# A change to a kernel

A Trainium2 kernel in raw Bass. Each change is traced through the code before it is run; then its result is given, and at the end why.

## The inputs

From the reference program:

~~~python
kernel_name = 'mk_gnn_resnorm_d4_gnn_r32_3d069d'
~~~

The reference program's inputs, by name, type and shape:

~~~text
x: float32 [3125, 96]
src: int32 [103125]
dst: int32 [103125]
edge_type_8: int32 [103125]
L0_gnn_gamma: float32 [11]
L1_gnn_qW: float32 [96, 96]
L1_gnn_kW: float32 [96, 96]
L1_gnn_vW: float32 [96, 96]
L2_gnn_weights: float32 [2, 8, 8, 12, 12]
L2_gnn_loop_w: float32 [2, 96, 96]
L2_gnn_bias: float32 [2, 96]
L3_gnn_W0: float32 [2, 96, 96]
L3_gnn_b0: float32 [2, 96]
L3_gnn_W1: float32 [2, 96, 96]
L3_gnn_b1: float32 [2, 96]
L3_gnn_W2: float32 [2, 192, 96]
L3_gnn_b2: float32 [2, 96]
~~~

## The kernel

This version passes the check below. Parts that the changes do not touch are left out, as marked.

~~~python
import math
from contextlib import ExitStack
import concourse.bass as bass
from concourse import mybir
F32 = mybir.dt.float32
F16 = mybir.dt.float16
BF16 = mybir.dt.bfloat16
I32 = mybir.dt.int32
U16 = mybir.dt.uint16
I16 = mybir.dt.int16
ALU = mybir.AluOpType
ACT = mybir.ActivationFunctionType
AX_X = mybir.AxisListType.X
P = 128
N = 3125
D = 96
NT = -(-N // P)
NP = NT * P
LAST = N - (NT - 1) * P
E = 103125
GCH = 13
NCH = -(-E // (P * GCH)) * GCH
HP = P // 2
NHALF = 2 * NCH
GROW = NCH // GCH
QROW = NHALF // GCH
STEPS = 10
# ... lines 28 to 35 stand in the diff
H = 4
DH = D // H
HW = 32
R = 8
NB = 8
SUB = D // NB
QB = 400
NQB = NP // QB
# ... lines 44 to 50 left out
SLOTS = 3
# ... lines 52 to 54 left out
class Chain:
    def __init__(self, eng, sem):
        self.eng, self.sem, self.n = eng, sem, 0
    def __call__(self, ins):
        self.n += 1
        ins.then_inc(self.sem, 1)
        self.eng.wait_ge(self.sem, self.n)
        return self.n
def gnn_kernel(nc, a, out):
    with ExitStack() as top:
        def new_sb(ctx):
            return lambda name, shape, dt: ctx.enter_context(nc.sbuf_tensor(name, shape, dt))
        in_use = []
        def sem(name):
            in_use.append(nc.alloc_semaphore(name=name))
            return in_use[-1]
# ... lines 71 to 74 left out
        sb = new_sb(top)
# ... lines 76 to 79 left out
        table_dram = nc.dram_tensor("table_dram", [R * NP, 2 * D], F16, kind="Internal").ap()
        x = sb("x", [P, NT, D], F32)
        ident = sb("ident", [P, P], F32)
        NR = 4
        dacc = sb("dacc", [P, NT, NR], F32)
# ... lines 85 to 87 left out
        gather_tab = sb("gather_tab", [1, NT, 2], I32)
        flat = sb("flat", [P, NP], F32)
        HW2 = R * D // 2
        wqk = sb("wqk", [P, 2 * D], F32)
        w_qk = [wqk[0:D, k * D:(k + 1) * D] for k in range(2)]
# ... lines 93 to 95 left out
        qk_scale = sb("scale", [P, 2], F32)
        negs = sb("negs", [P, 1], F32)
        ct_ctx = ExitStack()
        ct = ct_ctx.enter_context(nc.sbuf_tensor("ct", [P, NT, NT, P], F16))
        l0_ctx = ExitStack()
        sb = new_sb(l0_ctx)
# ... lines 102 to 121 stand in the diff
        xone = sb("xone", [1, 1], F32)
        some = wqk[:, 64:64 + NT]
        deg = wqk[:, 89:89 + NT]
        identh = wqk[:, 0:64].bitcast(F16)
        with ExitStack() as ph:
            sb = new_sb(ph)
            s_in = sem("setup_in")
            s_pool = sem("setup_pool")
            s_dve = sem("setup_dve")
            s_pe = sem("setup_pe")
            s_tab = sem("setup_tab")
            words = lambda t, n: ct[0:QROW, t:t + 2, :, :].rearrange("p a s d -> p (a s d)").bitcast(F32)[:, 0:n]
            dst_cm = words(4, GCH * HP).bitcast(I32).rearrange("r (c p) -> r c p", p=HP)
            src_em, dst_em, typ_em = (ct[:, t:t + 1, :, :].rearrange("p a s d -> p (a s d)").bitcast(I32)[:, 0:NCH] for t in (6, 7, 8))
# ... lines 136 to 155 stand in the diff
                    e.dma_start(dst_em[:], a["dst_em"]).then_inc(s_dst, 16)
                    e.dma_start(src_em[:], a["src_em"]).then_inc(s_src, 16)
                    e.dma_start(typ_em, a["typ_em"]).then_inc(s_typ, 16)
                    e.dma_start(dst_cm, a["dst_cm"].rearrange("r c p -> (r c p)").rearrange("(q c p) -> q c p", c=GCH, p=HP)).then_inc(s_in, 16)
                    e.wait_ge(s_in, 16)
                    e.dma_start(x[:], a["x_pt"]).then_inc(s_x_in, 16)
                    e.dma_start(gam[:], a["gamma"].partition_broadcast(P)).then_inc(s_x_in, 16)
                    e.wait_ge(s_edge, 1)
                    e.wait_ge(s_pool, MARGINS)
                    late = NCHP + NCH
                    e.dma_start(edge_col[0:HP, NCHP:late], edge_col[HP:P, 0:NCH]).then_inc(s_shift, 16)
                    e.dma_start(edge_col[HP:P, NCHP:late - 1], edge_col[0:HP, 1:NCH]).then_inc(s_shift, 16)
                    e.dma_start(edge_sv[0:HP, NCHP:late, :].rearrange("p c k -> p (c k)"),
                                edge_sv[HP:P, 0:NCH, :].rearrange("p c k -> p (c k)")).then_inc(s_shift, 16)
                    e.dma_start(edge_sv[HP:P, NCHP:late - 1, :].rearrange("p c k -> p (c k)"),
                                edge_sv[0:HP, 1:NCH, :].rearrange("p c k -> p (c k)")).then_inc(s_shift, 16)
                    e.wait_ge(s_tab, 1)
                    e.dma_start(tile_tab[:], mi[:, :]).then_inc(s_in, 16)
                    e.wait_ge(s_in, 32)
                    e.wait_ge(s_x_in, 32)
                    e.wait_ge(s_shift, 64)
# ... lines 177 to 191 stand in the diff
                                      base=0, pattern=[[-1, P]], channel_multiplier=1))
                    c(e.tensor_copy(identh[:], ident[:]))
                    c(e.memset(padrow[:], 1.0))
                    c(e.affine_select(out=padrow[:], in_=padrow[:], compare_op=ALU.is_ge, fill=0.0,
                                      base=-N, pattern=[[P, NT]], channel_multiplier=1))
                @block.vector
                def _(e):
# ... lines 199 to 209 stand in the diff
                    c(e.tensor_copy(edge_sv[:, 0:NCH, 0], src_em[:]))
                    e.wait_ge(s_typ, 16)
                    e.tensor_scalar(edge_sv[:, 0:NCH, 1].bitcast(I16), typ_em, float(1 << 11), float(15 << 10), ALU.mult, ALU.add).then_inc(s_edge, 1)
                    e.wait_ge(s_in, 16)
# ... lines 214 to 229 stand in the diff
                    e.wait_ge(s_pe, 1)
                    c(e.tensor_reduce(mb[:, 0, :], turned[:, 0, :, 0:QROW], AX_X, ALU.max))
                    e.wait_ge(s_x_in, 32)
                    largest(0)
# ... lines 234 to 256 stand in the diff
                @block.tensor
# ... lines 258 to 265 stand in the diff
            c(e.tensor_scalar(power, bound, 2.0 ** -60, None, ALU.max))
            c(e.tensor_scalar(power.bitcast(I32), power.bitcast(I32), 0x7F800000, None, ALU.bitwise_and))
            c(e.tensor_scalar(scale.bitcast(I32), power.bitcast(I32), -1.0, float((254 + 14) << 23), ALU.mult, ALU.add))
        def load_relations(e, of, s_load):
            for g in range(NB):
                r0 = g * SUB
                for b in range(2):
                    e.dma_start(bd[r0:r0 + SUB, b, 0:HW2].rearrange("i (r c) -> i r c", c=D)[:, :, r0:r0 + SUB],
                                a["weights"][of, b * R // 2:(b + 1) * R // 2, g, :, :].rearrange("r i o -> i r o")).then_inc(s_load, 16)
            e.dma_start(bd[0:D, 0, HW2:], a["loop_w"][of]).then_inc(s_load, 16)
            e.dma_start(bd[D:D + 1, 0, HW2:], a["bias"][of:of + 1, :]).then_inc(s_load, 16)
        LOADS = 2 * NB + 2
        def load(e, ap, least, most):
            return nc.values_load(ap, engines=[e.engine], min_val=least, max_val=most,
# ... lines 280 to 286 stand in the diff
            sb = new_sb(ph)
            s_sel = sem("cnt_sel")
            s_code = sem("cnt_code")
# ... lines 290 to 295 stand in the diff
            s_row_out = sem("cnt_row_out")
            s_ct_out = sem("cnt_ct_out")
            s_stored = [sem(f"cnt_stored{k}") for k in range(2)]
            s_zero = sem("cnt_zero")
            s_prep, s_xt, s_xone, s_xall, s_xread, s_gtab, s_gtab_in = (
# ... lines 301 to 321 stand in the diff
                    e.reg_mov(r, 0)
                return regs
# ... lines 324 to 330 stand in the diff
                        for w in range(WPT):
# ... lines 332 to 354 stand in the diff
                            k = w % 2
                            e.reg_mov(free, past)
                            e.reg_mov(past, n)
# ... lines 358 to 372 stand in the diff
                        ts = PARTS[i]
                        e.wait_ge(s_turn_out, NR * ts.stop + 2)
                        c(e.tensor_reduce(deg[:, ts], dacc[:, ts, :], AX_X, ALU.add))
                        c(e.tensor_scalar(dinv[:, ts], deg[:, ts], 1.0, None, ALU.max))
                        c(e.tensor_scalar(some[:, ts], deg[:, ts], 1.0, None, ALU.min))
                        e.reciprocal(rdeg[:, ts], dinv[:, ts]).then_inc(s_sq, 1)
                    def rows_scaled(i):
# ... lines 380 to 382 left out
                        c(e.scalar_tensor_tensor(val[:, ts, :], x[:, ts, :], scale[:, 0:1],
                                                 dinv[:, ts].unsqueeze(2).to_broadcast([P, ts.stop - ts.start, D]), ALU.mult, ALU.mult))
                    def rows_split(i):
                        ts = PARTS[i]
                        c(e.tensor_copy(u[0][:, ts, 0, :], val[:, ts, :]))
                        c(e.tensor_tensor(u[0][:, ts, 1, :], val[:, ts, :], u[0][:, ts, 0, :], ALU.subtract))
                    with e.Fori(0, NT - 1) as t:
# ... lines 390 to 395 left out
                    e.wait_ge(s_used, e.snap(n) + 1)
# ... lines 397 to 402 left out
                    c(e.tensor_scalar(gc[:, 1:2], gc[:, 1:2], ROUND_UP, None, ALU.add))
                    c(e.tensor_scalar(gc[:, 1:2], gc[:, 1:2], -ROUND_UP, float(SLOTS), ALU.add, ALU.max))
                    c(e.tensor_copy(gi[:, 1:2], gc[:, 1:2]))
                    c(e.tensor_scalar(gc[:, 1:2], gc[:, 1:2], -float(GG), float(NCHG), ALU.mult, ALU.add))
                    c(e.tensor_scalar(gc[:, 0:1], gc[:, 0:1], gc[:, 1:2], None, ALU.min))
                    e.tensor_copy(gi[:, 0:1], gc[:, 0:1]).then_inc(s_gtab, 1)
# ... lines 409 to 414 left out
                def _(e):
                    e.sem_inc(s_used, 1)
                    e.wait_ge(s_zero, 1)
                    n = e.alloc_register("cnt_pe_done")
                    e.reg_mov(n, 0)
                    def window(t, w, groups, first):
                        b, k = w % RING, w % 2
                        before = max(v for v in range(w - WPT, w) if v % WPT % RING == b)
                        if first and w == 2:
                            e.wait_ge(s_xread, 1)
# ... lines 425 to 442 stand in the diff
                            e.wait_ge(s_out, t * WPT + WPT)
                        for s in range(*rounds[q]):
                            mm = e.transpose(turn[q % 2][:, s - rounds[q][0], :],
                                             ct[:, bass.ds(t, 1), s, :].rearrange("p o d -> p (o d)"), identh[:])
                        mm.then_inc(s_turn, 1)
                    def tile(t, first):
                        groups = groups_of(e, t)
                        for w in range(WPT):
                            window(t, w, groups, first)
                            if not first and w in turned_after:
                                turn_round(t - 1, turned_after[w])
                    e.sem_inc(s_turn_out, 2)
                    e.transpose(counts[0:1, 2, 0:P], xpart[:, 5:6], ident[:]).then_inc(s_xt, 1)
                    e.wait_ge(s_xone, 1)
                    e.matmul(codes[:, 2, 0:1], ones[:], xone[:], start=True, stop=True).then_inc(s_xall, 1)
                    tile(0, True)
                    with e.Fori(1, NT) as t:
                        tile(t, False)
                    for q in range(NR):
                        turn_round(NT - 1, q)
                @block.scalar
# ... lines 464 to 486 stand in the diff
                        e.wait_ge(s_turn, t * NR + (q + 1))
                        a0, a1 = rounds[q]
# ... lines 489 to 501 stand in the diff
                    tile(1, False, True)
                    with e.Fori(2, NT - 1) as t:
                        tile(t, False, False)
                    def root(i):
                        e.wait_ge(s_sq, i + 1)
# ... lines 507 to 513 stand in the diff
                            root(1)
                    root(2)
                @block.sync
                def _(e):
                    def tile(t, first):
                        for q in range(NQ):
                            if q == NQ - 1 and not first:
                                row(t - 1)
                            e.wait_ge(s_out, t * WPT + 2 * (q + 1))
                            e.dma_start(code_dram[bass.ds(t, 1), :, q, :, :].rearrange("o p s d -> (o p) (s d)"),
                                        stage[:, q % 2, :, :].rearrange("p s d -> p (s d)")).then_inc(s_stored[q % 2], 16)
                        e.dma_start(ct_dram[bass.ds(t, 1), :, :].rearrange("o p n -> (o p) n"),
                                    ct[:, bass.ds(t, 1), :, :].rearrange("p o s d -> p (o s d)")).then_inc(s_ct_out, 16)
                    def row(t):
                        e.wait_ge(s_turn_out, t * NR + (NR + 2))
                        e.dma_start(c_dram[bass.ds(t, 1), :, :].rearrange("o p n -> (o p) n"), crow).then_inc(s_row_out, 16)
                    tile(0, True)
                    with e.Fori(1, NT) as t:
# ... lines 532 to 538 left out
        def fill_and_load(e_block, name, dest, s_one, clear, load, more=None):
            @e_block.gpsimd
            def _(e):
                for k, tensor in enumerate(clear):
                    e.memset(tensor, 0.0).then_inc(s_one, 1)
                    e.wait_ge(s_one, k + 1)
                e.memset(dest[D:D + 1, :], 1.0).then_inc(s_one, 1)
                e.wait_ge(s_one, len(clear) + 1)
# ... lines 547 to 550 left out
            def _(e):
                if clear:
                    e.wait_ge(s_one, len(clear))
# ... lines 554 to 556 left out
        def norm_and_turn_phase(name, dest, clear, load, more=None):
            G = NT // 5
            tiles = lambda g: slice(5 * g, 5 * g + 5)
            with ExitStack() as ph:
# ... lines 561 to 563 left out
                banks = [ph.enter_context(nc.psum_tensor(f"{name}_bank{k}", [P, 8, P], F32)) for k in range(3)]
                s_dve, s_mean, s_sq, s_var, s_std, s_x, s_mm, s_out, s_one = (
                    sem(f"{name}_{k}") for k in ("dve", "mean", "sq", "var", "std", "x", "mm", "out", "one"))
                with nc.Block() as block:
# ... lines 568 to 588 left out
                    def _(e):
                        for i in range(G + 3):
# ... lines 591 to 601 left out
                            if i >= 3:
                                g = i - 3
                                e.wait_ge(s_mm, g + 1)
                                e.activation(dest[0:D, 5 * g * P:(5 * g + 5) * P],
                                             banks[g % 3][0:D, 0:5, :].rearrange("p a b -> p (a b)"), ACT.Copy).then_inc(s_out, 1)
                    @block.tensor
                    def _(e):
                        for g in range(G):
                            e.wait_ge(s_x, 5 * g + 5)
                            if g >= 3:
                                e.wait_ge(s_out, g - 2)
# ... lines 613 to 615 left out
        with ExitStack() as ph:
# ... lines 617 to 635 left out
            s_code = [sem(f"l0_code{k}") for k in range(2)]
            s_odd, s_fold, s_read, s_any = (sem("l0_" + k) for k in ("odd", "fold", "read", "any"))
            s_mean, s_nsq, s_var, s_std, s_dn, s_xn, s_mm, s_out = (
                sem("ln0_" + k) for k in ("mean", "sq", "var", "std", "dve", "x", "mm", "out"))
            RS = 5
# ... lines 641 to 644 left out
            s_pre, s_pre_in, s_wmax, s_wtop = (sem("pre_" + k) for k in ("zero", "in", "max", "top"))
            sums = [ph.enter_context(nc.psum_tensor(f"sums{k}", [P, 512], F32)) for k in range(RS)]
            turned = ph.enter_context(nc.psum_tensor("ln0_turned", [P, 8, P], F32))
            group = lambda g: slice(5 * g, 5 * g + 5)
            with nc.Block() as block:
                @block.sync
                def _(e):
# ... lines 652 to 656 left out
                    def load_code(t, c, read_before):
                        if read_before is not None:
                            e.wait_ge(s_read, read_before)
                        e.dma_start(code[:, c % 2, :].bitcast(U16), code_dram[bass.ds(t, 1), :, :, :, :].rearrange("o p q s d -> (o p) (q s d)")
                                    ).then_inc(s_code[c % 2], 16)
# ... lines 662 to 673 left out
                def _(e):
                    e.memset(wmax[:], 0.0).then_inc(s_pre, 1)
                    e.wait_ge(s_wmax, 2)
                    e.partition_all_reduce(wtop[:], wmax[:], P, bass.bass_isa.ReduceOp.max).then_inc(s_wtop, 1)
                    e.wait_ge(s_wtop, 1)
                @block.tensor
                def _(e):
                    e.sem_inc(s_u, NT)
                    e.sem_inc(s_free, RS)
                    def turn(g):
                        e.wait_ge(s_xn, 5 * g + 5)
                        if g:
                            e.wait_ge(s_out, g)
# ... lines 687 to 710 left out
                def _(e):
# ... lines 712 to 718 left out
                    def digits(c, k, before):
                        if k == 0:
                            e.wait_ge(s_code[c % 2], before * 8 + 16 * (c // 2 + 1))
# ... lines 722 to 730 left out
                    def any_digit():
# ... lines 732 to 737 left out
                        e.tensor_reduce(three_in[:], odd, AX_X, ALU.max).then_inc(s_any, 1)
# ... lines 739 to 743 left out
                    def tile(n, k, t, par, last):
# ... lines 745 to 747 left out
                        e.tensor_reduce(Sb, sums[t % RS][:, 0:2 * D].rearrange("p (k d) -> p d k", k=2),
                                        AX_X, ALU.add).then_inc(s_s, 1)
# ... lines 750 to 752 left out
                        if not last:
                            e.wait_ge(s_hi, n + 1)
                            e.scalar_tensor_tensor(new[:, t, 1, :], Sb, rdeg[:, t:t + 1], new[:, t, 0, :],
                                                   ALU.mult, ALU.subtract).then_inc(s_u, 1)
# ... lines 757 to 814 left out
                def _(e):
# ... lines 816 to 819 left out
                    def above_three(t, q, before):
                        s0, s1 = PIECE[q]
                        e.wait_ge(s_over, before)
                        e.activation(turned[:, 0:s1 - s0, :], ct[:, bass.ds(t, 1), s0:s1, :].rearrange("p o s d -> p (o s) d"),
                                     ACT.Relu, bias=minus3[:], accum_out=over[:, bass.ds(t, 1), q]).then_inc(s_over, 1)
                    def turned_out(g):
                        e.wait_ge(s_mm, g + 1)
                        e.activation(flat[0:D, 5 * g * P:(5 * g + 5) * P], turned[0:D, 0:5, :].rearrange("p a b -> p (a b)"),
                                     ACT.Copy).then_inc(s_out, 1)
# ... lines 829 to 856 left out
        def transpose_phase(name, source, dest, clear, load, relu=False):
            with ExitStack() as ph:
                s_mm, s_out, s_one = sem(name + "_mm"), sem(name + "_out"), sem(name + "_one")
                banks = [ph.enter_context(nc.psum_tensor(f"{name}_bank{k}", [P, 4, P], F32)) for k in range(4)]
                groups = [(g, min(NT, g + 4)) for g in range(0, NT, 4)]
                with nc.Block() as block:
# ... lines 863 to 872 left out
                    def _(e):
                        for n, (g0, g1) in enumerate(groups):
                            e.wait_ge(s_mm, n + 1)
                            turned = banks[n % 4][0:D, 0:g1 - g0, :].rearrange("p a b -> p (a b)")
# ... lines 877 to 881 left out
        sb = new_sb(rel_ctx)
# ... lines 883 to 888 left out
        with ExitStack() as ph:
# ... lines 890 to 895 left out
            low = [sb(f"low{k}", [D, NP], F16) for k in range(2)]
# ... lines 897 to 923 left out
            with ExitStack() as prep:
# ... lines 925 to 928 left out
                banks = [prep.enter_context(nc.psum_tensor(f"l1_bank{k}", [P, 512], F32)) for k in range(8)]
# ... lines 930 to 989 left out
            with ExitStack() as main:
# ... lines 991 to 1005 left out
                with nc.Block() as block:
# ... lines 1007 to 1028 left out
                    def _(e):
# ... lines 1030 to 1040 left out
                        def sums(b, j):
                            e.wait_ge(s_pr, b * NT + (j + 1 + UR))
                            if j == 0:
                                e.wait_ge(s_acc, b + 1)
                            for h in range(H):
                                mm = e.matmul(acc[h * HW:(h + 1) * HW, 0:QC], v[:, j, h, :], pr[j % UR][:, h, :],
                                              start=(j == 0), stop=(j == NT - 1), skip_group_check=True)
                            mm.then_inc(s_pv, 1)
# ... lines 1049 to 1127 left out
        with ExitStack() as ph:
# ... lines 1129 to 1132 left out
            ones = sb("ones", [2, P], F32)
# ... lines 1134 to 1137 left out
            MR = 4
# ... lines 1139 to 1143 left out
            base = sb("base", [P, NT], F32)
# ... lines 1145 to 1151 left out
            zero = sb("zero", [P, 512], F16)
# ... lines 1153 to 1156 left out
            weight = sb("weight", [P, 1], F32)
# ... lines 1158 to 1162 left out
            src_em, dst_em, typ_em = (scratch[:, k * NCH:(k + 1) * NCH] for k in range(3))
# ... lines 1164 to 1179 left out
            for layer in range(2):
# ... lines 1181 to 1187 left out
                def relation_mask(e, t, r):
                    up = 10 - 2 * r
                    turned = mask[:, r % MR, :, :].rearrange("p s d -> p (s d)").bitcast(I32)
                    words = code[:, t % SLOTS, :, :, :].rearrange("p q s d -> p (q s d)").bitcast(I32)
# ... lines 1192 to 1195 left out
                halves = lambda t, k: tab[:, t, :, k * D:(k + 1) * D].rearrange("p (b r) d -> p b r d", b=2)
# ... lines 1197 to 1203 left out
                s_dve, s_most, s_mt, s_diag, s_mp, s_sc = (sem(nm + k) for k in ("tdve", "most", "most_t", "diag", "most_p", "sc"))
# ... lines 1205 to 1230 left out
                if layer == 0:
                    with ExitStack() as ph:
# ... lines 1233 to 1237 left out
                        bank = ph.enter_context(nc.psum_tensor("ln1_bank", [P, 8, 512], F32))
                        table = [bank[:, 2 * k:2 * k + 2, :] for k in range(3)]
                        att = five(table[2]).rearrange("p (t h c) -> p t h c", h=H, c=HW)
                        turned = five(bank[:, 6:8, :])
# ... lines 1242 to 1244 left out
                        s_att, s_read, s_mean, s_sq, s_var, s_std, s_x, s_one = (
# ... lines 1246 to 1403 left out
                else:
                    with ExitStack() as tb:
                        bank = tb.enter_context(nc.psum_tensor("ht1_bank", [P, 8, 512], F32))
                        table = [bank[:, 2 * k:2 * k + 2, :] for k in range(3)]
                        turned = [five(bank[:, 4:6, :]), five(bank[:, 6:8, :])]
# ... lines 1409 to 1471 left out
                with ExitStack() as ga:
                    s_free, s_acc = (sem(nm + k) for k in ("free", "acc"))
                    s_oh, s_idx, s_g, s_used, s_rest = (sem(nm + k) for k in ("oh", "idx", "g", "used", "rest"))
# ... lines 1475 to 1480 left out
                    bank = ga.enter_context(nc.psum_tensor(nm + "bank", [P, 8, 512], F32))
# ... lines 1482 to 1495 left out
                    def chunk_at(e, first, group):
                        return nc.s_assert_within(e.snap(first + group * GG), 0, NCHG - GG,
                                                  skip_runtime_bounds_check_because="the table's first chunk leaves room for all groups")
# ... lines 1499 to 1502 left out
                    with nc.Block() as block:
# ... lines 1504 to 1511 left out
                        def _(e):
# ... lines 1513 to 1535 left out
                            for g in range(GT):
                                first = first_chunk(e, g)
# ... lines 1538 to 1546 left out
                        def _(e):
# ... lines 1548 to 1560 left out
                            def products(g, k):
                                for j in range(GG):
                                    mm = e.matmul(gacc[g % 2], goh[:, k, j, :], ggot[:, k, j, :], start=(k == 0 and j == 0), stop=False,
                                                  skip_group_check=True)
# ... lines 1565 to 1582 left out
                            def irregular_edges():
                                for b in range(NRB):
                                    e.matmul(rest[:, b, 0:5 * D], zero[:, 0:P], zero[:, 0:5 * D], start=True, stop=False,
                                             skip_group_check=True)
# ... lines 1587 to 1605 left out
                        def _(e):
# ... lines 1607 to 1625 left out
                            past = [counter(e, f"dve_past{k}", 0) for k in range(2)]
# ... lines 1627 to 1631 left out
                            def rest_added(b):
                                for t in range(5 * b, min(TD, 5 * b + 5)):
                                    ins = e.scalar_tensor_tensor(goal[:, t, :], rest[:, b, (t % 5) * D:(t % 5 + 1) * D], rds[:, t:t + 1],
                                                                 goal[:, t, :], ALU.mult, ALU.add)
                                ins.then_inc(s_rest, 1)
                            def one_hots(g, first, at, k, n):
# ... lines 1638 to 1640 left out
                                for j in range(GG):
                                    ins = e.tensor_scalar(goh[:, k, j, :], lane[:], grel[:, k, j:j + 1], 2.0 ** -14,
# ... lines 1643 to 1689 left out
        ct = ct_ctx.enter_context(nc.sbuf_tensor("ct_again", [P, NT, NT, P], F16))
        with ExitStack() as ph:
# ... lines 1692 to 1722 left out
            RS = 3
# ... lines 1724 to 1738 left out
                s_one, s_wt, s_wc, s_wm, s_wo = (sem(nm + k) for k in ("one", "wt", "wc", "wm", "wo"))
# ... lines 1740 to 2106 left out
~~~

## The check

Each version is built for the chip and then run in the instruction-level simulator with its race detector on. The run must end, and the outputs must be finite and agree with the reference within bounds. A version can fail by a data race, a semaphore race, a deadlock, NaN or inf, wrong values, a read of memory that it has not written, or a refusal by the build. The simulator fills memory that was never written with NaN and refuses most reads of bytes that still belong to an earlier tile.

## Change 1, to the kernel above

~~~diff
--- before.py
+++ after.py
@@ -28,8 +28,12 @@
 DW = 16
 WPT = P // DW
 NW = NP // DW
-WC = NT * DW
-GRP = 5
+SW = DW // 2
+WPS = P // SW
+NWS = NP // SW
+WC = NT * SW
+GRP = 3
+PAIR = 2 * GRP
 NCHP = -(-NCH // GRP) * GRP
 DQ = 2 * DW
 NQ = P // DQ
@@ -102,20 +106,21 @@
         gam = sb("gam", [P, STEPS + 1], F32)
         dinv = sb("dinv", [P, NT], F32)
         gi = sb("gi", [NT, 2], I32)
-        onehots = sb("onehots", [P, 2 * GRP * (P + WC)], BF16)
-        u = [onehots[:, 0:NT * 2 * D].bitcast(F16).rearrange("p (t k d) -> p t k d", k=2, d=D)]
+        onehots = sb("onehots", [P, max(2 * PAIR * (P + WC), NT * 2 * D + 4 * D)], F16)
+        u = [onehots[:, 0:NT * 2 * D].rearrange("p (t k d) -> p t k d", k=2, d=D)]
         power = sb("xpower", [P, 1], F32)
         scale = sb("xscale", [P, 2], F32)
         xall = sb("xall", [P, 1], F32)
         edge_ctx = ExitStack()
         sb = new_sb(edge_ctx)
-        tile_tab = sb("tile_tab", [1, NT, WPT + 1], I32)
-        iota = sb("iota", [P, WC], F16)
+        tile_tab = sb("tile_tab", [1, NT, WPS + 1], I32)
+        iota = sb("iota", [P, WC, 2], F16)
         edges = sb("edges", [P, 4 * NCHP], F32)
         edge_col = edges[:, 0:2 * NCHP]
         edge_sv = edges[:, 2 * NCHP:].bitcast(F16).rearrange("p (c k) -> p c k", k=2)
         val = edges[:, 0:NT * D].rearrange("p (t d) -> p t d", d=D)
-        woff = sb("woff", [P, NW], F32)
+        woff = onehots[:, 2 * PAIR * (P + WC):2 * PAIR * (P + WC) + 2 * NWS].bitcast(F32)
+        assert 2 * PAIR * (P + WC) + 2 * NWS <= NT * 2 * D
         gc = sb("gc", [NT, 2], F32)
         ones = sb("ones_row", [1, P], F32)
         xpart = sb("xpart", [P, 6], F32)
@@ -136,20 +141,21 @@
             place = ct[:, 0:2, :, :].rearrange("p a s d -> p (a s d)").bitcast(F32)[:, 0:2 * NCH].rearrange("p (k c) -> p k c", k=2)
             cmm = sb("cmm", [QROW, GCH, 2], F32)
             lent = onehots[:].bitcast(F32)
-            wstart = lent[0:QROW, 0:NW]
+            starts = onehots[0:QROW, 0:NWS]
+            best = lent[0:QROW, NWS // 2:NWS // 2 + 2 * NWS].rearrange("q (k t w) -> q k t w", k=2, w=WPS)
             cfwd = sb("cfwd", [QROW, GCH], F32)
             cbwd = sb("cbwd", [QROW, GCH], F32)
-            hit = words(2, NW * GCH).rearrange("r (w c) -> r w c", c=GCH)
-            best = lent[0:QROW, NW:3 * NW].rearrange("q (k t w) -> q k t w", k=2, w=WPT)
-            mb = sb("mb", [NT, 2, WPT], F32)
-            mc = sb("mc", [NT, WPT + 1], F32)
-            mi = sb("mi", [NT, WPT + 1], I32)
-            low = sb("low", [NT, WPT], F32)
+            hits = ct[0:QROW, 9:13, :, :].rearrange("p a s d -> p (a s d)")[:, 0:2 * GCH * NWS].rearrange("p (k c w) -> p k c w", k=2, w=NWS)
+            by_tile = ct[0:NT, 13, :, :].rearrange("p s d -> p (s d)").bitcast(F32)
+            mb = by_tile[:, 0:2 * WPS].rearrange("p (k w) -> p k w", k=2)
+            mc, mi = by_tile[:, 32:32 + WPS + 1], by_tile[:, 64:64 + WPS + 1].bitcast(I32)
+            low = by_tile[:, 96:96 + WPS]
+            assert 2 * WPS <= 32
             s_edge = sem("setup_edge")
             s_shift = sem("setup_shift")
             s_x_in, s_dst, s_src, s_typ = (sem("setup_" + k) for k in ("x_in", "dst", "src", "typ"))
-            turned = ph.enter_context(nc.psum_tensor("setup_turned", [NT, 2, WPT, P], F32))
-            MARGINS, IDENT, FIRST_HALF = 7, 12, 14
+            turned = ph.enter_context(nc.psum_tensor("setup_turned", [NT, 2, WPS, P], F32))
+            MARGINS, IDENT, FIRST_HALF = 7, 12, [0, 0]
             with nc.Block() as block:
                 @block.sync
                 def _(e):
@@ -177,15 +183,15 @@
                 @block.gpsimd
                 def _(e):
                     c = Chain(e, s_pool)
-                    c(e.iota(wstart[:], [[DW, NW]], base=0, channel_multiplier=0, allow_small_or_imprecise_dtypes=True))
+                    c(e.iota(starts, [[SW, NWS]], base=0, channel_multiplier=0, allow_small_or_imprecise_dtypes=True))
                     c(e.iota(cfwd[:], [[1, GCH]], base=1, channel_multiplier=GCH, allow_small_or_imprecise_dtypes=True))
                     c(e.iota(cbwd[:], [[-1, GCH]], base=NHALF, channel_multiplier=-GCH, allow_small_or_imprecise_dtypes=True))
                     c(e.memset(edge_col[:, NCH:NCHP], -1.0e6))
                     c(e.memset(edge_col[:, NCHP + NCH - 1:], -1.0e6))
                     c(e.memset(edge_sv[:, NCH:NCHP, :], 0.0))
                     c(e.memset(edge_sv[:, NCHP + NCH - 1:, :], 0.0))
-                    c(e.iota(iota[:], [[1, WC]], base=0, channel_multiplier=0, allow_small_or_imprecise_dtypes=True))
-                    c(e.iota(woff[:], [[-WC, NW]], base=0, channel_multiplier=0, allow_small_or_imprecise_dtypes=True))
+                    c(e.iota(iota[:], [[1, WC], [0, 2]], base=0, channel_multiplier=0, allow_small_or_imprecise_dtypes=True))
+                    c(e.iota(woff, [[-WC, NWS]], base=0, channel_multiplier=0, allow_small_or_imprecise_dtypes=True))
                     c(e.memset(ones[:], 1.0))
                     c(e.memset(ident[:], 0.0))
                     c(e.affine_select(out=ident[:], in_=ident[:], compare_op=ALU.not_equal, fill=1.0,
@@ -199,11 +205,11 @@
                     c = Chain(e, s_dve)
                     e.wait_ge(s_dst, 16)
                     c(e.tensor_copy(place[:, 0, :], dst_em[:]))
-                    c(e.tensor_scalar(dst_em[:], dst_em[:], DW.bit_length() - 1, None, ALU.arith_shift_right))
-                    c(e.tensor_scalar(place[:, 1, :], dst_em[:], float(WC - DW), None, ALU.mult))
+                    c(e.tensor_scalar(dst_em[:], dst_em[:], SW.bit_length() - 1, None, ALU.arith_shift_right))
+                    c(e.tensor_scalar(place[:, 1, :], dst_em[:], float(WC - SW), None, ALU.mult))
                     c(e.tensor_tensor(place[:, 0, :], place[:, 0, :], place[:, 1, :], ALU.add))
                     e.wait_ge(s_src, 16)
-                    c(e.tensor_scalar(dst_em[:], src_em[:], 7, DW.bit_length() - 1, ALU.arith_shift_right, ALU.logical_shift_left))
+                    c(e.tensor_scalar(dst_em[:], src_em[:], 7, SW.bit_length() - 1, ALU.arith_shift_right, ALU.logical_shift_left))
                     c(e.tensor_copy(place[:, 1, :], dst_em[:]))
                     c(e.tensor_tensor(edge_col[:, 0:NCH], place[:, 0, :], place[:, 1, :], ALU.add))
                     c(e.tensor_scalar(src_em[:], src_em[:], P - 1, None, ALU.bitwise_and))
@@ -214,16 +220,26 @@
                     c(e.tensor_reduce(cmm[:, :, 0], dst_cm, AX_X, ALU.min))
                     c(e.tensor_reduce(cmm[:, :, 1], dst_cm, AX_X, ALU.max))
                     e.wait_ge(s_pool, 3)
-                    bc = lambda v: v.unsqueeze(1).to_broadcast([QROW, NW, GCH])
-                    bw = lambda v: v.unsqueeze(2).to_broadcast([QROW, NW, GCH])
                     halves = lambda k: best[:, k, :, :].rearrange("p t w -> p (t w)")
-                    c(e.tensor_tensor(hit, bc(cmm[:, :, 1]), bw(wstart[:]), ALU.is_ge))
-                    c(e.tensor_tensor(hit, hit, bc(cbwd[:]), ALU.mult))
-                    c(e.tensor_reduce(halves(0), hit, AX_X, ALU.max))
-                    c(e.tensor_scalar(wstart[:], wstart[:], float(DW), None, ALU.add))
-                    c(e.tensor_tensor(hit, bc(cmm[:, :, 0]), bw(wstart[:]), ALU.is_lt))
-                    c(e.tensor_tensor(hit, hit, bc(cfwd[:]), ALU.mult))
-                    c(e.tensor_reduce(halves(1), hit, AX_X, ALU.max))
+                    c(e.tensor_scalar(cmm[:, :, 0], cmm[:, :, 0], -float(SW), None, ALU.add))
+                    def reached(k, bound, compare, weight):
+                        for at in range(GCH):
+                            ins = e.tensor_scalar(hits[:, k, at, :], starts, bound[:, at:at + 1], weight[:, at:at + 1],
+                                                  compare, ALU.mult)
+                        c(ins)
+                    def most_of(k):
+                        left = GCH
+                        while left > 2:
+                            half = left // 2
+                            c(e.tensor_tensor(hits[:, k, 0:half, :], hits[:, k, 0:half, :], hits[:, k, left - half:left, :], ALU.max))
+                            left -= half
+                        c(e.tensor_tensor(halves(k), hits[:, k, 0, :], hits[:, k, 1, :], ALU.max))
+                    reached(0, cmm[:, :, 1], ALU.is_le, cbwd)
+                    most_of(0)
+                    FIRST_HALF[0] = c.n
+                    reached(1, cmm[:, :, 0], ALU.is_gt, cfwd)
+                    most_of(1)
+                    FIRST_HALF[1] = c.n
                     def largest(g):
                         c(e.tensor_reduce(xpart[:, g:g + 1], x[:, 5 * g:5 * g + 5, :], mybir.AxisListType.XY, ALU.max,
                                           apply_absolute_value=True))
@@ -234,23 +250,23 @@
                     e.wait_ge(s_pe, 2)
                     c(e.tensor_reduce(mb[:, 1, :], turned[:, 1, :, 0:QROW], AX_X, ALU.max))
                     ROUND_UP = 12582912.0
-                    c(e.tensor_scalar(mc[:, 0:WPT], mb[:, 0, :], -1.0, float(NHALF), ALU.mult, ALU.add))
-                    c(e.tensor_scalar(low[:], mc[:, 0:WPT], 0.5, -0.25, ALU.mult, ALU.add))
+                    c(e.tensor_scalar(mc[:, 0:WPS], mb[:, 0, :], -1.0, float(NHALF), ALU.mult, ALU.add))
+                    c(e.tensor_scalar(low[:], mc[:, 0:WPS], 0.5, -0.25, ALU.mult, ALU.add))
                     c(e.tensor_scalar(low[:], low[:], ROUND_UP, -ROUND_UP, ALU.add, ALU.add))
                     c(e.tensor_copy(gc[:, 0:1], low[:, 0:1]))
-                    c(e.tensor_scalar(gc[:, 1:2], mb[:, 1, WPT - 1:WPT], 0.5, 0.25, ALU.mult, ALU.add))
-                    c(e.tensor_tensor(mb[:, 1, :], mb[:, 1, :], mc[:, 0:WPT], ALU.subtract))
-                    c(e.tensor_reduce(mc[:, WPT:WPT + 1], mb[:, 1, :], AX_X, ALU.max))
-                    one = mc[:, WPT:WPT + 1]
+                    c(e.tensor_scalar(gc[:, 1:2], mb[:, 1, WPS - 1:WPS], 0.5, 0.25, ALU.mult, ALU.add))
+                    c(e.tensor_tensor(mb[:, 1, :], mb[:, 1, :], mc[:, 0:WPS], ALU.subtract))
+                    c(e.tensor_reduce(mc[:, WPS:WPS + 1], mb[:, 1, :], AX_X, ALU.max))
+                    one = mc[:, WPS:WPS + 1]
                     c(e.tensor_scalar(one, one, (2 * GRP - 1) / 2, 1.0 / (2 * GRP), ALU.add, ALU.mult))
                     c(e.tensor_scalar(one, one, ROUND_UP, None, ALU.add))
                     c(e.tensor_scalar(one, one, -ROUND_UP, 1.0, ALU.add, ALU.max))
-                    c(e.tensor_copy(mi[:, WPT:WPT + 1], one))
-                    c(e.scalar_tensor_tensor(mc[:, 0:WPT], low[:], -2.0, mc[:, 0:WPT], ALU.mult, ALU.add))
+                    c(e.tensor_copy(mi[:, WPS:WPS + 1], one))
+                    c(e.scalar_tensor_tensor(mc[:, 0:WPS], low[:], -2.0, mc[:, 0:WPS], ALU.mult, ALU.add))
                     c(e.tensor_scalar(one, one, -float(GRP), float(NCHP), ALU.mult, ALU.add))
                     c(e.tensor_scalar(low[:], low[:], one, None, ALU.min))
-                    c(e.scalar_tensor_tensor(mc[:, 0:WPT], mc[:, 0:WPT], float(NCHP), low[:], ALU.mult, ALU.add))
-                    e.tensor_copy(mi[:, 0:WPT], mc[:, 0:WPT]).then_inc(s_tab, 1)
+                    c(e.scalar_tensor_tensor(mc[:, 0:WPS], mc[:, 0:WPS], float(NCHP), low[:], ALU.mult, ALU.add))
+                    e.tensor_copy(mi[:, 0:WPS], mc[:, 0:WPS]).then_inc(s_tab, 1)
                     for g in range(1, NT // 5):
                         largest(g)
                     c(e.tensor_reduce(xpart[:, 5:6], xpart[:, 0:5], AX_X, ALU.max))
@@ -258,8 +274,8 @@
                 def _(e):
                     e.wait_ge(s_pool, IDENT)
                     for k in range(2):
-                        e.wait_ge(s_dve, FIRST_HALF + 4 * k)
-                        for w in range(WPT):
+                        e.wait_ge(s_dve, FIRST_HALF[k])
+                        for w in range(WPS):
                             mm = e.transpose(turned[:, k, w, 0:QROW], best[:, k, :, w], ident[0:QROW, 0:QROW])
                         mm.then_inc(s_pe, 1)
         def power_of_two(c, e, power, bound, scale):
@@ -280,7 +296,7 @@
                                   skip_runtime_bounds_check_because="the tables hold tiles and chunks that exist")
         ROUND = 7
         rounds = [(q, min(NT, q + ROUND)) for q in range(0, NT, ROUND)]
-        assert len(rounds) == NR and WC <= 512 and 2 * NR == WPT
+        assert len(rounds) == NR and 2 * WC <= 512 and 2 * NR == WPT and WPS == 2 * WPT
         RING = 3
         turned_after = {1: 0, 3: 1, 4: 2, 6: 3}
         with ExitStack() as ph:
@@ -290,6 +306,7 @@
             s_one = sem("cnt_one")
             s_hot = sem("cnt_hot")
             s_used = sem("cnt_used")
+            s_full = sem("cnt_full")
             s_out = sem("cnt_out")
             s_turn = sem("cnt_turn")
             s_turn_out = sem("cnt_turn_out")
@@ -301,21 +318,23 @@
                 sem("cnt_" + k) for k in ("prep", "xt", "xone", "xall", "xread", "gtab", "gtab_in"))
             PARTS = [slice(0, NT - 2), slice(NT - 2, NT - 1), slice(NT - 1, NT)]
             s_sq, s_sqo = sem("l0_sqrt_in"), sem("l0_sqrt_out")
-            sel = wqk[:, 114:114 + 4 * GRP].rearrange("p (k g c) -> p k g c", k=2, c=2)
-            col = wqk[:, 134:134 + 2 * GRP].rearrange("p (k g) -> p k g", k=2)
+            sel = wqk[:, 114:114 + 2 * PAIR].bitcast(F16).rearrange("p (k c g) -> p k c g", k=2, c=2)
+            col = wqk[:, 134:134 + PAIR].bitcast(F16).rearrange("p (k g) -> p k g", k=2)
             s_col = sem("cnt_col")
-            codehot = onehots[:, 0:2 * GRP * P].rearrange("p (k g s) -> p k g s", k=2, g=GRP)
+            twos = lambda v: v.rearrange("p (k g s c) -> p k g s c", k=2, g=GRP, c=2)
+            codehot = twos(onehots[:, 0:2 * PAIR * P])
             words = [flat[:, a:b] for a, b in ((0, NP // 2), (NP // 2, NP // 2 + NT * DQ), (NP // 2 + NT * DQ, NP))]
-            srchot = words[2].bitcast(BF16)[:, 0:2 * GRP * P].rearrange("p (k g s) -> p k g s", k=2, g=GRP)
-            hot = onehots[:, 2 * GRP * P:].rearrange("p (k g c) -> p k g c", k=2, g=GRP)
-            zero = sb("cnt_zeros", [P, WC], BF16)
+            srchot = twos(words[2].bitcast(F16)[:, 0:2 * PAIR * P])
+            hot = twos(onehots[:, 2 * PAIR * P:2 * PAIR * (P + WC)])
+            chunk_of = lambda v, k, j: v[:, k, j // 2, :, j % 2]
+            zero = onehots[:, NT * 2 * D:NT * 2 * D + P]
             crow = words[0].bitcast(F16)
             stage = words[1].bitcast(U16).rearrange("p (k s d) -> p k s d", k=2, s=NT)
             counts = ph.enter_context(nc.psum_tensor("counts", [P, RING, 512], F32))
             codes = ph.enter_context(nc.psum_tensor("codes", [P, RING, 512], F32))
             turn = [ph.enter_context(nc.psum_tensor(f"turn{k}", [P, ROUND + 1, P], F16)) for k in range(2)]
             def groups_of(e, t):
-                return load(e, tile_tab[0:1, bass.ds(t, 1), WPT], 1, NCHP // GRP)
+                return load(e, tile_tab[0:1, bass.ds(t, 1), WPS], 1, NCHP // GRP)
             def three(e, name):
                 regs = [e.alloc_register(f"cnt_{name}_{k}") for k in ("done", "past", "free")]
                 for r in regs:
@@ -324,7 +343,7 @@
             with nc.Block() as block:
                 @block.gpsimd
                 def _(e):
-                    e.sem_inc(s_hot, 1)
+                    e.sem_inc(s_code, 1)
                     n, past, free = three(e, "pool")
                     with e.Fori(0, NT) as t:
                         groups = groups_of(e, t)
@@ -332,23 +351,32 @@
                             e.reg_mov(free, past)
                             e.reg_mov(past, n)
                             with e.Fori(0, groups) as g:
-                                first = load(e, tile_tab[0:1, bass.ds(t, 1), w], 0, 2 * NCHP - GRP)
-                                chunk = nc.s_assert_within(e.snap(g * GRP + first), 0, 2 * NCHP - GRP,
-                                                           skip_runtime_bounds_check_because="the table's first chunk leaves room for all groups")
-                                e.wait_ge(s_hot, e.snap(free) + 1)
-                                e.tensor_tensor(col[:, w % 2, :], edge_col[:, bass.ds(chunk, GRP)],
-                                                woff[:, bass.ds(t * WPT + w, 1)].to_broadcast([P, GRP]),
-                                                ALU.add).then_inc(s_col, 1)
-                                e.tensor_copy(sel[:, w % 2, :, :], edge_sv[:, bass.ds(chunk, GRP), :]).then_inc(s_sel, 1)
+                                chunks = []
+                                for h in range(2):
+                                    first = load(e, tile_tab[0:1, bass.ds(t, 1), 2 * w + h], 0, 2 * NCHP - GRP)
+                                    chunks.append(nc.s_assert_within(
+                                        e.snap(g * GRP + first), 0, 2 * NCHP - GRP,
+                                        skip_runtime_bounds_check_because="the table's first chunk leaves room for all groups"))
+                                e.wait_ge(s_code, e.snap(free) + 1)
+                                for h in range(2):
+                                    ins = e.tensor_copy(sel[:, w % 2, :, h * GRP:(h + 1) * GRP],
+                                                        edge_sv[:, bass.ds(chunks[h], GRP), :].rearrange("p g c -> p c g"))
+                                ins.then_inc(s_sel, 1)
+                                for h in range(2):
+                                    ins = e.tensor_tensor(col[:, w % 2, h * GRP:(h + 1) * GRP], edge_col[:, bass.ds(chunks[h], GRP)],
+                                                          woff[:, bass.ds(t * WPS + (2 * w + h), 1)].to_broadcast([P, GRP]), ALU.add)
+                                ins.then_inc(s_col, 1)
                                 e.reg_add(n, n, 1)
                                 e.reg_mov(free, n)
                 @block.vector
                 def _(e):
                     c = Chain(e, s_prep)
-                    e.memset(zero[:], 0.0).then_inc(s_zero, 1)
+                    e.memset(zero, 0.0).then_inc(s_zero, 1)
                     e.wait_ge(s_xt, 1)
                     e.tensor_reduce(xone[:], counts[0:1, 2, 0:P], AX_X, ALU.max).then_inc(s_xone, 1)
                     n, past, free = three(e, "dve")
+                    every = lambda v, m: v.unsqueeze(1).to_broadcast([P, GRP, m, 2])
+                    each = lambda v, m: v.rearrange("p (g c) -> p g c", c=2).unsqueeze(2).to_broadcast([P, GRP, m, 2])
                     def tile(t):
                         groups = groups_of(e, t)
                         for w in range(WPT):
@@ -358,15 +386,14 @@
                             with e.Fori(0, groups):
                                 e.wait_ge(s_used, e.snap(free) + 1)
                                 e.wait_ge(s_sel, e.snap(n) + 1)
-                                for j in range(GRP):
-                                    ins = e.tensor_scalar(codehot[:, k, j, :], iota[:, 0:P], sel[:, k, j, 0:1],
-                                                          sel[:, k, j, 1:2], ALU.is_equal, ALU.mult)
-                                ins.then_inc(s_code, 1)
+                                e.tensor_tensor(srchot[:, k, :, :, :], every(iota[:, 0:P, :], P), each(sel[:, k, 0, :], P),
+                                                ALU.is_equal).then_inc(s_one, 1)
                                 e.wait_ge(s_col, e.snap(n) + 1)
-                                for j in range(GRP):
-                                    ins = e.tensor_scalar(hot[:, k, j, :], iota[:], col[:, k, j:j + 1],
-                                                          None, ALU.is_equal)
-                                ins.then_inc(s_hot, 1)
+                                e.tensor_tensor(hot[:, k, :, :, :], every(iota[:], WC), each(col[:, k, :], WC),
+                                                ALU.is_equal).then_inc(s_hot, 1)
+                                e.wait_ge(s_one, e.snap(n) + 1)
+                                e.tensor_tensor(codehot[:, k, :, :, :], srchot[:, k, :, :, :], each(sel[:, k, 1, :], P),
+                                                ALU.mult).then_inc(s_code, 1)
                                 e.reg_add(n, n, 1)
                                 e.reg_mov(free, n)
                     def degrees(i):
@@ -425,18 +452,21 @@
                         if not first or before >= 0:
                             e.wait_ge(s_out, t * WPT + (before + 1))
                         for bank in (codes, counts):
-                            e.matmul(bank[:, b, 0:WC], zero[:, 0:P], zero[:], start=True, stop=False, skip_group_check=True)
+                            e.matmul(bank[:, b, 0:2], zero, zero[:, 0:2], start=True, stop=False, skip_group_check=True)
                         with e.Fori(0, groups):
-                            e.wait_ge(s_hot, e.snap(n) + 2)
-                            for j in range(GRP):
-                                e.matmul(codes[:, b, 0:WC], codehot[:, k, j, :], hot[:, k, j, :],
+                            e.wait_ge(s_hot, e.snap(n) + 1)
+                            for j in range(PAIR):
+                                h = j // GRP
+                                e.matmul(counts[:, b, h * WC:(h + 1) * WC], chunk_of(srchot, k, j), chunk_of(hot, k, j),
                                          start=False, stop=False, skip_group_check=True)
-                            e.wait_ge(s_one, e.snap(n) + 1)
-                            for j in range(GRP):
-                                mm = e.matmul(counts[:, b, 0:WC], srchot[:, k, j, :], hot[:, k, j, :],
+                            e.wait_ge(s_code, e.snap(n) + 2)
+                            for j in range(PAIR):
+                                h = j // GRP
+                                mm = e.matmul(codes[:, b, h * WC:(h + 1) * WC], chunk_of(codehot, k, j), chunk_of(hot, k, j),
                                               start=False, stop=False, skip_group_check=True)
                             mm.then_inc(s_used, 1)
                             e.reg_add(n, n, 1)
+                        e.matmul(codes[:, b, 0:2], zero, zero[:, 0:2], start=False, stop=True, skip_group_check=True).then_inc(s_full, 1)
                     def turn_round(t, q):
                         e.wait_ge(s_turn_out, t * NR + (q + 1))
                         if q == 0:
@@ -464,23 +494,16 @@
                 def _(e):
                     e.wait_ge(s_xall, 1)
                     e.activation(xall[:], codes[:, 2, 0:1], ACT.Copy).then_inc(s_xread, 1)
-                    n, past = (e.alloc_register(f"cnt_act_{k}") for k in ("done", "past"))
-                    e.reg_mov(n, 0)
-                    def ones(w, groups):
-                        e.reg_mov(past, n)
-                        with e.Fori(0, groups):
-                            e.wait_ge(s_code, e.snap(n) + 1)
-                            e.activation(srchot[:, w % 2, :, :], codehot[:, w % 2, :, :], ACT.Sign).then_inc(s_one, 1)
-                            e.reg_add(n, n, 1)
-                    def window_out(t, w, upto, first):
+                    def window_out(t, w, first):
                         q, h = w // 2, w % 2
                         if h == 0 and (q >= 2 or not first):
                             e.wait_ge(s_stored[q % 2], t * 32 + q // 2 * 16)
-                        e.wait_ge(s_used, e.snap(upto) + 1)
-                        e.activation(ct[:, bass.ds(t, 1), :, w * DW:(w + 1) * DW].rearrange("p o s d -> p (o s) d"),
-                                     counts[:, w % RING, 0:WC].rearrange("p (s d) -> p s d", d=DW), ACT.Copy)
-                        e.activation(stage[:, q % 2, :, h * DW:(h + 1) * DW],
-                                     codes[:, w % RING, 0:WC].rearrange("p (s d) -> p s d", d=DW), ACT.Copy).then_inc(s_out, 1)
+                        e.wait_ge(s_full, t * WPT + (w + 1))
+                        sums = lambda bank: bank[:, w % RING, 0:2 * WC].rearrange("p (h s d) -> p h s d", h=2, d=SW)
+                        e.activation(ct[:, bass.ds(t, 1), :, w * DW:(w + 1) * DW].rearrange("p o s (h d) -> p h (o s) d", h=2),
+                                     sums(counts), ACT.Copy)
+                        e.activation(stage[:, q % 2, :, h * DW:(h + 1) * DW].rearrange("p s (h d) -> p h s d", h=2),
+                                     sums(codes), ACT.Copy).then_inc(s_out, 1)
                     def row_out(t, q, first):
                         if q == 0 and not first:
                             e.wait_ge(s_row_out, t * 16)
@@ -489,13 +512,11 @@
                         e.activation(crow[:, a0 * P:a1 * P], turn[q % 2][:, 0:a1 - a0, :].rearrange("p s d -> p (s d)"),
                                      ACT.Copy, accum_out=dacc[:, bass.ds(t, 1), q]).then_inc(s_turn_out, 1)
                     def tile(t, first, second):
-                        groups = groups_of(e, t)
                         for w in range(WPT):
-                            ones(w, groups)
                             if w:
-                                window_out(t, w - 1, past, first)
+                                window_out(t, w - 1, first)
                             elif not first:
-                                window_out(t - 1, WPT - 1, past, second)
+                                window_out(t - 1, WPT - 1, second)
                             if not first and w - 1 in turned_after:
                                 row_out(t - 1, turned_after[w - 1], second)
                     tile(0, True, False)
@@ -507,7 +528,7 @@
                         e.activation(dinv[:, PARTS[i]], rdeg[:, PARTS[i]], ACT.Sqrt).then_inc(s_sqo, 1)
                     root(0)
                     tile(NT - 1, False, False)
-                    window_out(NT - 1, WPT - 1, n, False)
+                    window_out(NT - 1, WPT - 1, False)
                     for q in range(NR):
                         row_out(NT - 1, q, False)
                         if q == 0:
~~~

### Trace

1. Hunks in order.
 - Constants: SW=8, WPS=16, NWS=400, WC=25*8=200, GRP=3, PAIR=6, so NCH=806 and NCHP=807.
 - SBUF: `onehots` becomes F16 with max(3936, 5184)=5184 columns. `woff` moves into it, `iota` becomes doubled pairs, and `tile_tab` has 17 entries per tile.
 - Setup: `starts` and `best` are redrawn in `onehots` and `hits` in `ct`, and `by_tile` (mb, mc, mi, low) moves into `ct`. PSUM `turned` doubles, and `FIRST_HALF` becomes a recorded list.
 - Pool iotas and DVE shifts use SW. The window search becomes `reached`/`most_of`. The table arithmetic uses WPS.
 - Counting: new `s_full`; `sel`, `col`, `codehot`, `srchot`, `hot` and `zero` are redrawn. Pool fills two subwindows per trip, and DVE builds three paired one-hots. PE gets six chunks per bank, small zero matmuls and `s_full`. ACT loses `ones`.

2. Does the shared layout of `onehots` collide? In setup, `starts` is F16 columns 0:400. `best` starts at F32 word 200 and runs for 800 words, which is F16 400:2000. `woff` is 3936:4736. In counting, `codehot` is 0:1536, `hot` 1536:3936, `woff` 3936:4736 and `zero` 4800:4928. All are disjoint. `u` covers 0:4800, so it overwrites `woff` and `hot`, but not `zero`, which the closing matmul still reads. The printed `e.wait_ge(s_used, e.snap(n) + 1)` follows every PE group, and through `s_col` every Pool read of `woff`. The exact place of `rows_split` is in left-out lines; it already needed dead `codehot` bytes.

3. Is `ct` scratch disjoint? `place` is in tiles 0-1, `dst_cm` starts in tile 4 and takes 1664 halves, and the edge arrays are in 6, 7 and 8. `hits` needs 2*13*400=10400 of the 12800 halves in 9:13. In tile 13 the F32 ranges are 0:32, 32:49, 64:81 and 96:112. The table DMA reads `mi` after `s_tab`, which DVE raises with the last `mi` write. No clash.

4. Is the search right in F16? Starts are multiples of 8 up to 3192, exact in F16. The weights reach at most 1612, under 2048, hence exact. Both pointer scalars are F32, which satisfies the shared dtype. `starts <= max` repeats the old comparison. `starts > min - 8` equals `min < start + 8`, since cmm column 0 is lowered first through the chain. `most_of` goes 13 -> (0:6 with 7:13) 7 -> (0:3 with 4:7) 4 -> 2 -> one. Nothing is skipped. The 13 writes before it share one increment on the last; DVE's queue is strict FIFO and the wait is on that last write.

5. Does PE see the correct half? `FIRST_HALF[0]=c.n` follows `most_of(0)`, and index 1 follows `most_of(1)`. The vector body precedes the tensor body in the code, so the values are set before use if bodies are traced in order. Pool's count is still 12 at the identity and 7 at the margins. `turned` takes 2*16*128*4 = 16 KiB, exactly eight banks. Half 0 lies in banks 0-3 and half 1 in 4-7, so the DVE reduction of half 0 and the PE writes of half 1 do not meet in a bank. No other setup PSUM tensor is printed.

6. Column codes: `place` gives (dst>>3)*200 + dst%8 + (src>>7)*8, and `woff` subtracts 200 per subwindow. A match lies in 0..199, with layout s*8+d. The group count is round((x+2.5)/6): x=6 gives 1 and x=7 gives 2, a correct ceiling. The largest first chunk is 807+804=1611, equal to the load bound.

7. Shapes of the pairs: `sel` has 12 words = 24 halves = 2*2*6, and `col` has 6 words = 12 halves. `srchot` needs 1536 of the 1600 halves in words[2]. `every` has free dims [3, m, 2] with steps 0,2,1, and `each` has steps 2,0,1. The three free dims fit the three 3-D patterns that the Trainium skill's DVE operand page names. `chunk_of` returns chunk j for j=0..5, and h=j//3 agrees with Pool's `h*GRP` slices. The iota pattern fills both members of a pair.

8. Semaphores, trip n=0: Pool raises `s_code` to 1, passes `free+1=1`, and writes sel (s_sel=1) and col (s_col=1). DVE passes s_used>=1 and s_sel>=1, raises s_one=1, then after s_col raises s_hot=1. It waits s_one>=1 and raises s_code=2. PE waits s_hot>=1, which follows srchot in DVE order, and then s_code>=2. It raises s_used=2. In trip 1 of the same window Pool needs s_code>=2 and DVE s_used>=2, which are the exact releases. At a window start, `free` is the count at the end of window w-2, matching buffer w%2. On the last trip the same offsets hold. Are Pool's first copies covered by the second's increment? Each core serves its own partitions in sequence, and completion gathers all cores, so they are.

9. PSUM: the start=True matmul on columns 0:2 clears the bits of the whole bank over all four quadrants, by the Trainium skill's PSUM page. Groups are at least 1, so columns 0:200 and 200:400 are each overwritten first and then accumulated. The closing matmul adds zero and raises s_full. ACT waits `t*WPT + (w+1)`: 1 for tile 0 window 0, 200 for the last. MATMULs complete in order, so the counts are complete too. Bank reuse still waits on s_out: w=0 of a later tile uses before=-2, which is window 6, bank 0. Banks total 3+3+2=8. ACT's outputs have dims h, s, d = 2, 25, 8 on both sides.

10. Does dropping `Sign` alter counts? Margin entries have src 0 and code 0, so the new srchot is 1 at row 0 where it used to be 0. Their `hot` row must be zero. The margin col is -1e6 minus up to 79800, stored now in F16, whose range ends at 65504, so it becomes -inf. For the last subwindow low=min(805,804) with one group, so a margin column is certainly read. An equality with -inf yields 0, and no arithmetic follows on col. Nothing NaN reaches a product. Other distant columns round above 2048, never into 0..199. Only a finiteness check on intermediates would object, and the check text speaks of outputs being finite.

11. Code values reach 2^14 (exponent field 15+2*7=29), finite in F16. Space: `tile_tab` grows 800 bytes, while `woff`'s own 800 bytes, the zero tensor and 192 bytes of `onehots` go. The total does not grow.

12. Weighing: no ordering, layout or value fault was found. The riskiest new access is `col` in F16 holding -inf, closed by `ALU.is_equal` as its only reader. The next is `woff` inside `onehots`, closed by the assertion against `NT * 2 * D` and the `s_used` wait. The forecast is a pass, with the infinity in `col` as the main residual risk.

Verdict before the run: it passes the check (chance of passing: 70 in 100).

### Result

The version produced NaN or inf.

~~~text
NonfiniteError: wqk has 64000 nonfinite elements, 41.66666666666667%
~~~

## Trying a fix

Step 10 found this: the margin's -inf in `col`, stored in `wqk`. The broadcast read has 128*3*200*2 = 153600 elements; 64000 are 200 times 320 margin entries, 128 unshifted plus 192 shifted. Each margin value must stay finite in F16 and miss 0..199 under all 400 offsets.

~~~diff
--- before.py
+++ after.py
@@ -187,6 +187,6 @@
                     c(e.iota(cfwd[:], [[1, GCH]], base=1, channel_multiplier=GCH, allow_small_or_imprecise_dtypes=True))
                     c(e.iota(cbwd[:], [[-1, GCH]], base=NHALF, channel_multiplier=-GCH, allow_small_or_imprecise_dtypes=True))
-                    c(e.memset(edge_col[:, NCH:NCHP], -1.0e6))
-                    c(e.memset(edge_col[:, NCHP + NCH - 1:], -1.0e6))
+                    c(e.memset(edge_col[:, NCH:NCHP], 20000.5))
+                    c(e.memset(edge_col[:, NCHP + NCH - 1:], 20000.5))
                     c(e.memset(edge_sv[:, NCH:NCHP, :], 0.0))
                     c(e.memset(edge_sv[:, NCHP + NCH - 1:, :], 0.0))
~~~

The margin sum is 20000.5 minus 200 per subwindow, from 20000.5 down to -59799.5, finite in F16. Only offset 20000 brings it into the range, and 0.5 is exact in F16 and equals no integer of `iota`. Rounding of larger magnitudes stays outside 0..199. No count or space changes. The remaining risk is a fault behind the first, such as reuse of `onehots` by `u` after the last window, whose lines are partly left out. Chance of passing: 82 in 100.

The patched version passed the check.

The run confirms that finite margins suffice for the check; the patched version was not run on a chip. The patch removes the overflow and gives up no overlap, only the margin's distance from every column. By the code, the margin rows of `hot` are zeros with either sentinel, so the patch only quiets the check and mends no wrong value. "miss 0..199 under all 400 offsets" is too strong: offset 20000 gives 0.5, inside that range, so a margin need miss only its integers. The `F16` view of `col` is another place to mend.

## Why change 1 failed

The deciding rule comes from the message: a nonfinite value in a float operand that a VectorE instruction reads stops the run, though no output holds it. Before the change `col` was an F32 view of `wqk`, in which the sentinel plus any `woff` stayed finite.

On a chip `is_equal` against -inf matches no iota value, and `col` has no other reader, so the one-hot would be the same zeros. Only the checker objects. That follows from the code and is not run.

The trace in hindsight. Step 10 reached the exact place and discarded it. It derived that the margin "becomes -inf" and that a margin column is "certainly read", then closed with "Only a finiteness check on intermediates would object, and the check text speaks of outputs being finite." It took for granted that the simulator looks only at outputs. The check text also lists "NaN or inf" as a failure of its own, without limiting it to outputs. Step 12 repeated the error by saying that `ALU.is_equal` as the only reader closes the access. That argument protects the values but not the finiteness of what is read.

The lines `c(e.memset(edge_col[:, NCH:NCHP], -1.0e6))` and the `bitcast(F16)` on `col` were enough for a forecast of NaN or inf. The patched version passed with new margin values alone, so no second failure of this check stood behind the first.

To carry over. When a buffer is narrowed to F16, push the largest sentinel through it, and treat an inf in any F16 operand of a VectorE instruction as a failure of this check even if a comparison would absorb it. A smaller sentinel can stay finite, but then check that no offset added to it lands on a value to be matched. BF16 keeps a large sentinel finite, but then check that the integers to be matched stay within 256.
